# A change to a kernel

A Trainium2 kernel in raw Bass. Each change is traced through the code before it is run; then its result is given, and at the end why.

## The kernel

This version passes the check below. Parts that the changes do not touch are left out, as marked.

~~~python
import math
from contextlib import ExitStack
import numpy as np
import concourse.bass as bass
from concourse import mybir
F32 = mybir.dt.float32
BF16 = mybir.dt.bfloat16
I32 = mybir.dt.int32
ALU = mybir.AluOpType
ACT = mybir.ActivationFunctionType
AX = mybir.AxisListType
P = 128
T = 2048
E = 256
KT = E // P
NT = T // P
CH = 512
NC = T // CH
TPC = CH // P
H = 16
D0 = E // H
HP = H // KT
# ... lines 23 to 31 left out
def bc(ap, axis, n):
    a = ap.unsqueeze(axis)
    shape = list(a.shape)
    shape[axis] = n
    return a.broadcast_to(shape)
class Steps:
    def __init__(self, eng, sem):
        self.eng, self.sem, self.n = eng, sem, 0
# ... lines 40 to 45 left out
    def link(self, ins):
        self.mark(ins)
        self.sync()
def constants():
    f = np.float32
    c = {}
    i = np.arange(P)
    c["ident"] = np.eye(P, dtype=f)
    freq = (f(1.0 / 1024.0) ** np.linspace(0.0, 1.0, D0 // 4, dtype=f)).astype(f)
    freq = np.concatenate([freq, np.zeros(D0 // 4, f)])
    th = np.arange(T, dtype=f)[:, None] * freq[None, :]
    cos, sin = np.cos(th).astype(f), np.sin(th).astype(f)
    rope = np.stack([np.concatenate([cos, cos], 1), np.concatenate([sin, -sin], 1)])
    c["rope0"] = np.ascontiguousarray(rope.reshape(2, NT, P, D0).transpose(2, 0, 1, 3))
    start = 2.0 ** (-2.0 ** (-(math.log2(H) - 3)))
    slopes = np.array([start * start ** h for h in range(H)], dtype=f)
    r = np.exp(-slopes.astype(np.float64)).astype(f).astype(np.float64)
    diff = i[None, :] - i[:, None]
    c["dmask"] = np.where(diff[:, None, :] >= 0, r[None, :, None] ** np.maximum(diff, 0)[:, None, :], 0.0).astype(f)
    c["kdecay"] = (r[None, :] ** (P - 1.0 - i[:, None])).astype(f)
    heads = (np.arange(E) // D0).reshape(KT, P).T
    c["qdecay"] = (r[heads][:, :, None] ** (i[None, None, :] + 1.0)).astype(f)
    c["chunkdecay"] = (r[heads] ** float(P)).astype(f)
    c["headmask"] = (i[:, None] // D0 == np.arange(HP)[None, :]).astype(f)
    c["blockdiag"] = (i[:, None] // D0 == i[None, :] // D0).astype(f)
    neg = f(-1e30)
    c["mask_q"] = np.where(i[None, :] <= i[:, None], f(0), neg)
    c["mask_k"] = np.where(i[:, None] <= i[None, :], f(0), neg)
    back = i[:, None] + P - np.arange(2 * P)[None, :]
    c["mask_w"] = np.where((back >= 0) & (back < WIN3), f(0), neg)
    h = np.ones((1, 1), f)
    while h.shape[0] < P:
        h = np.block([[h, h], [h, -h]])
    c["hadamard"] = h.astype(f)
    c["group64"] = (i[:, None] // 64 == i[None, :] // 64).astype(f)
    den = np.zeros((P, P), f)
    den[(i // 32) * 32 + D0, i] = 1.0
    c["sumrow"] = den
    inv = (1.0 / 10000.0 ** (np.arange(0, 64, 2, dtype=f) / f(64))).astype(f)
    ang = np.arange(T, dtype=f)[:, None] * inv[None, :]
    cos, sin = np.cos(ang).astype(f), np.sin(ang).astype(f)
    rope = np.stack([np.concatenate([cos, cos], 1), np.concatenate([-sin, sin], 1)])
    c["rope3"] = np.ascontiguousarray(rope.reshape(2, NT, P, 64).transpose(2, 0, 1, 3))
    return c
def setup(nc, ctx):
# ... lines 91 to 94 left out
    def sem(name):
        if name not in sems:
            sems[name] = ctx.enter_context(nc.semaphore(name))
        return sems[name]
    k.sem = sem
    k.X = sb("X", [P, NT, E])
    k.XT = sb("XT", [P, KT, T])
    k.ident = sb("ident", [P, P])
    k.identb = sb("identb", [P, P], BF16)
# ... lines 104 to 111 left out
    k.PS = ctx.enter_context(nc.psum_tensor("PS", [P, 8, CH], F32))
    k.f_ready, k.r_done = sem("chunk_out_ready"), sem("residual_summed")
    k.ve_done, k.rstd_done = sem("variance_ready"), sem("rstd_ready")
    k.xn_done, k.tr_done, k.xt_done = sem("x_normed"), sem("x_transposed"), sem("xt_ready")
# ... lines 116 to 130 left out
def tail_pe(k, pe, n, c, bank=T_BANK):
    if n >= NC:
        pe.wait_ge(k.xn_done, n - NC + 1)
    if n >= 1:
        pe.wait_ge(k.xt_done, n)
    for kt in range(KT):
# ... lines 137 to 140 left out
def tail_act(k, act, n, c, bank=T_BANK):
    act.wait_ge(k.tr_done, n + 1)
    act.activation(k.XT[:, :, CH * c:CH * (c + 1)], k.PS[:, bank:bank + 2, :], ACT.Copy).then_inc(k.xt_done, 1)
# ... lines 144 to 146 left out
def tail_dve(k, dve, st, n, c, row_scale=None):
# ... lines 148 to 159 left out
        last = dve.bn_stats(k.stats[:, j, :], k.R[:, j, :])
    st.link(last)
    for j in range(TPC):
        last = dve.bn_aggr(k.mv[:, j, :], k.stats[:, j, :])
    st.link(last)
    dve.tensor_scalar(k.ve[:, :], k.mv[:, :, 1], LN_EPS, None, ALU.add).then_inc(k.ve_done, 1)
    dve.wait_ge(k.rstd_done, n + 1)
    for j in range(TPC):
        last = dve.tensor_scalar(X[:, j, :], k.R[:, j, :], k.mv[:, j, 0:1], k.rstd[:, j:j + 1],
                                 ALU.subtract, ALU.mult)
    last.then_inc(k.xn_done, 1)
    dve.wait_ge(k.xn_done, n + 1)
def l0_alloc(k):
# ... lines 173 to 175 left out
    def take(shape, dt=F32):
        nonlocal o
        n = 1
        for s in shape[1:]:
            n *= s
        ap = v(o, shape, dt)
        o += n * (4 if dt == F32 else 2) // 4
        return ap
# ... lines 184 to 189 left out
    a.QB = take([P, 2, KT, HP, P])
# ... lines 191 to 194 left out
    a.rope = take([P, 2, NT, D0])
# ... lines 196 to 203 left out
    a.hmask = take([P, HP])
# ... lines 205 to 210 left out
    a.qk_mm, a.v_mm = s("l0_qk_projected"), s("l0_v_projected")
    a.rot, a.qk_free, a.y = s("l0_rotary_terms"), s("l0_qk_bank_free"), s("l0_rotated")
    a.v_ev, a.kd = s("l0_v_evacuated"), s("l0_k_decayed")
# ... lines 214 to 219 left out
def l0_sp(k, sp, I):
    a = k.l0
    for c in range(NC):
        sp.dma_start(k.X[:, TPC * c:TPC * (c + 1), :],
# ... lines 224 to 230 left out
    for dst, src in loads:
        sp.dma_start(dst, src).then_inc(a.ld, 16)
    a.nld = 16 * len(loads)
L0_LOADS = 16 * 13
def l0_pe(k, pe):
    a, PS = k.l0, k.PS
# ... lines 237 to 240 left out
    pe.wait_ge(k.xt_done, NC)
    def project(t):
        b = 2 * (t % 2)
        if t >= 2:
            pe.wait_ge(a.rot, t - 1)
        for kt in range(KT):
            last = pe.matmul(PS[:, b, :], k.XT[:, kt, P * t:P * (t + 1)], a.wqk[:, kt, :],
                             start=kt == 0, stop=kt == KT - 1)
        last.then_inc(a.qk_mm, 1)
        if t >= 2:
            pe.wait_ge(a.v_ev, t - 1)
        for kt in range(KT):
            last = pe.matmul(PS[:, b + 1, 0:E], k.XT[:, kt, P * t:P * (t + 1)], a.wv[:, kt, :],
                             start=kt == 0, stop=kt == KT - 1)
        last.then_inc(a.v_mm, 1)
    def turn(t):
        pe.wait_ge(a.y, t + 1)
        if t >= 2:
            pe.wait_ge(a.kT_ev, t - 1)
        for j in range(4):
            last = pe.transpose(PS[:, 4 + t % 2, P * j:P * (j + 1)], a.QK[:, t % 2, P * j:P * (j + 1)], k.ident[:, :])
        last.then_inc(a.qkT, 1)
    for t in range(NT):
        project(t)
        if t >= 1:
            turn(t - 1)
    turn(NT - 1)
    pe.wait_ge(a.kT_ev, NT)
    pe.wait_ge(a.qT_ev, NT)
    pe.wait_ge(a.v_ev, NT)
# ... lines 271 to 280 left out
    def v_of(t, kt):
        pieces = a.VM[:, t, :, :, :].rearrange("p g u (w d) -> p g (u w) d", d=D0)
        return pieces[:, HP // 2 * kt:HP // 2 * (kt + 1), 0:4:3, :]
    def out(t):
# ... lines 285 to 291 left out
        for kt in range(KT):
            pe.matmul(O[:, kt, :], a.KV[:, kt, :], a.QD[:, t, kt, :], start=True, stop=False)
            pe.wait_ge(a.at, 4 * t + 2 * kt + 2)
            for h in range(HP):
                g = 32 * (h // 2)
                last = pe.matmul(O[g:g + 32, kt, :], a.VM[:, t, (HP * kt + h) // 2, h % 2, :],
                                 a.AT[:, t % 2, HP * kt + h, :], start=False, stop=h % 2 == 1)
        last.then_inc(a.o, 1)
        for kt in range(KT):
# ... lines 301 to 305 left out
        for kt in range(KT):
# ... lines 307 to 330 left out
def l0_act(k, act, st):
    a, PS = k.l0, k.PS
# ... lines 333 to 335 left out
    for t in range(NT):
        act.wait_ge(a.v_mm, t + 1)
        b = 2 * (t % 2) + 1
        v4 = PS[:, b, 0:E].rearrange("p (g u d) -> p g u d", u=2, d=D0)
        act.activation(a.VM[:, t, :, 0, 0:D0], v4[:, :, 0, :], ACT.Copy)
        act.activation(a.VM[:, t, :, 1, D0:2 * D0], v4[:, :, 1, :], ACT.Copy).then_inc(a.v_ev, 1)
        act.wait_ge(a.qkT, t + 1)
        act.activation(a.QT[:, t, :, :], PS[:, 4 + t % 2, 0:E].rearrange("p (h i) -> p h i", h=KT), ACT.Copy)
        act.activation(a.KTr[:, t, :, :], PS[:, 4 + t % 2, E:2 * E].rearrange("p (h i) -> p h i", h=KT),
                       ACT.Copy).then_inc(a.kT_ev, 1)
    for t in range(NT):
        act.wait_ge(a.o, t + 1)
        O = PS[:, 4 + t % 2, 0:E].rearrange("p (h i) -> p h i", h=KT)
        act.activation(a.QT[:, t, :, :], O, ACT.Copy).then_inc(a.o_ev, 1)
# ... lines 350 to 354 left out
def l0_pool(k, pool, st):
# ... lines 356 to 361 left out
    st.link(pool.tensor_copy(k.identb[:, :], k.ident[:, :]))
    for t in range(NT):
# ... lines 364 to 369 left out
        pool.tensor_tensor(a.KD[:, t, :].rearrange("p (h d) -> p h d", h=H),
                           a.QK[:, t % 2, E:2 * E].rearrange("p (h d) -> p h d", h=H),
                           bc(a.kdecay, 2, D0), ALU.mult).then_inc(a.kd, 1)
    for t in range(NT):
# ... lines 374 to 376 left out
        for kt in range(KT):
            last = pool.tensor_tensor(a.QB[:, t % 2, kt, :, :], bc(a.QT[:, t, kt, :], 1, HP), bc(a.hmask, 2, P), ALU.mult)
# ... lines 379 to 383 left out
def l0_dve(k, dve, st):
    a, PS = k.l0, k.PS
    dve.wait_ge(a.ld, L0_LOADS)
    for kt in range(KT):
        last = dve.tensor_scalar(a.wo[:, kt, :], a.wo[:, kt, :], a.rmsw[:, kt:kt + 1], None, ALU.mult)
# ... lines 389 to 393 left out
    for t in range(NT):
# ... lines 395 to 398 left out
        h3 = lambda ap: ap.rearrange("p (h d) -> p h d", d=D0)
        x, t1, q = h3(PS[:, 2 * (t % 2), :]), h3(a.T1[:, t % 2, :]), h3(a.QK[:, t % 2, :])
        cos, sin = a.rope[:, 0, t, :], a.rope[:, 1, t, :]
        half = D0 // 2
        dve.tensor_tensor(t1, x, bc(cos, 1, 2 * H), ALU.mult)
        dve.tensor_tensor(q[:, :, 0:half], x[:, :, half:D0], bc(sin[:, 0:half], 1, 2 * H), ALU.mult)
        dve.tensor_tensor(q[:, :, half:D0], x[:, :, 0:half], bc(sin[:, half:D0], 1, 2 * H), ALU.mult).then_inc(a.rot, 1)
# ... lines 406 to 418 left out
    for t in range(NT):
# ... lines 420 to 422 left out
        st.link(dve.tensor_tensor(a.KVn, PS[:, 6, 0:E].rearrange("p (h i) -> p h i", h=KT), bc(a.bdiag, 1, KT), ALU.mult))
        for kt in range(KT):
# ... lines 425 to 432 left out
        tail_dve(k, dve, st, c, c, row_scale=a.rs)
# ... lines 434 to 442 left out
def add_bias(k, pool, s, bias, sem):
    for c in range(NC):
        pool.wait_ge(k.tr_done, NC * s + c + 1)
        X = k.X[:, TPC * c:TPC * (c + 1), :]
        pool.tensor_tensor(X, X, bc(bias, 1, TPC), ALU.add).then_inc(sem, 1)
def l0f_alloc(k):
# ... lines 449 to 454 left out
    a.bias = k.view(o + 1792, [P, E])
# ... lines 456 to 458 left out
def l0f_sp(k, sp, I):
    a = k.l0f
    sp.dma_start(a.w, I["L0_ffn_weight"].rearrange("(t p) e -> p t e", p=P)).then_inc(a.ld, 16)
    sp.dma_start(a.bias, I["L0_ffn_bias"].partition_broadcast(P)).then_inc(a.ld, 16)
def l0f_pe(k, pe):
    a = k.l0f
    pe.wait_ge(a.absd, 1)
    for kt in range(KT):
        last = pe.matmul(k.PS[:, 0, 0:E], k.ones[:, :], a.abs[:, kt, :], start=kt == 0, stop=kt == KT - 1)
    last.then_inc(a.sum, 1)
    pe.wait_ge(a.bwd, 1)
    def main(c):
        pe.wait_ge(k.xt_done, NC + c + 1)
        for j in range(TPC):
            t = TPC * c + j
            for kt in range(KT):
                last = pe.matmul(f_tile(k, j), k.XT[:, kt, P * t:P * (t + 1)], a.bw[:, kt, :],
# ... lines 476 to 484 left out
def l0f_pool(k, pool, st):
    a = k.l0f
    pool.wait_ge(a.ld, 32)
    add_bias(k, pool, 1, a.bias, a.biased)
    for c in range(NC):
        tail_pool(k, pool, st, NC + c)
def l0f_dve(k, dve, st):
    a = k.l0f
    dve.wait_ge(a.ld, 32)
    st.link(dve.tensor_scalar(a.bw, a.w, 0.0, 2.0, ALU.is_ge, ALU.mult))
    st.link(dve.tensor_scalar(a.bw, a.bw, -1.0, None, ALU.add))
    dve.wait_ge(a.sum, 1)
    st.link(dve.tensor_scalar(a.alpha, k.PS[:, 0, 0:E], 1.0 / E, None, ALU.mult))
    st.link(dve.tensor_tensor(a.bw, a.bw, bc(a.alpha, 1, KT), ALU.mult))
    st.link(dve.tensor_tensor(a.bw, a.bw, a.w, ALU.subtract))
    dve.tensor_tensor(a.bw, a.bw, a.w, ALU.add).then_inc(a.bwd, 1)
    for c in range(NC):
        dve.wait_ge(a.biased, c + 1)
        tail_dve(k, dve, st, NC + c, c)
# ... lines 504 to 510 stand in the diff
    o = 0
    def take(shape, dt=F32):
        nonlocal o
        n = 1
        for s in shape[1:]:
            n *= s
        ap = v(o, shape, dt)
        o += n * (4 if dt == F32 else 2) // 4
        return ap
# ... lines 520 to 526 stand in the diff
    a.mk = take([P, P])
# ... lines 528 to 545 stand in the diff
    a.ld = k.sem("l1_ld")
# ... lines 547 to 560 stand in the diff
    a.mtr = k.sem("l1_mtr")
    a.mt = k.sem("l1_mt")
    a.mrow = k.sem("l1_mrow")
    a.s2 = k.sem("l1_s2")
    a.e2 = k.sem("l1_e2")
    a.pv = k.sem("l1_pv")
    a.ot = k.sem("l1_ot")
    a.dn = k.sem("l1_dn")
    a.rd = k.sem("l1_rd")
    a.an = k.sem("l1_an")
    a.biased = k.sem("l1_biased")
    a.masks = k.sem("l1_masks")
def l1_sp(k, sp, I):
# ... lines 574 to 587 stand in the diff
def l1_units():
    for t in range(NT):
        nk = t // TPC + 1
        nh = {1: 4, 2: 2}.get(nk, 1)
        for h in range(0, H, nh):
            yield t, h, nh, nk, P * (t % TPC + 1)
def l1_blocks():
    for c in range(NC):
        for g in range(H // 4):
            for j in range(TPC * (c + 1)):
                yield c, g, j, P * max(0, j - TPC * c)
def l1_pe(k, pe):
# ... lines 600 to 638 stand in the diff
                w = CH if kc < nk - 1 else n
                last = pe.matmul(flat[:, o:o + w], a.QS[0:SROWS, h0 + i, P * t:P * (t + 1)],
                                 a.KS[0:SROWS, CH * kc:CH * kc + w], start=True, stop=kc < nk - 1)
            last = pe.matmul(flat[:, o + n - P:o + n], k.identb[:, :], a.mqb, start=False, stop=True)
        last.then_inc(a.s1, 1)
    pe.wait_ge(a.m1, u + 1)
    pe.wait_ge(a.mp, 1)
    for t in range(NT):
        last = pe.transpose(PSb[0:MROWS * H, t // 8, P * (t % 8):P * (t % 8) + P],
                            a.Mp[:, t, :, :].rearrange("p a h -> p (a h)"), k.identb[:, :])
# ... lines 649 to 651 left out
    rows = SROWS + MROWS
    blocks = list(l1_blocks())
    def score(n):
        c, g, j, lo = blocks[n]
        for half in range(2):
# ... lines 657 to 659 left out
            for i in range(2):
                b = 2 * (u % 3) + i
                q = a.QS[0:rows, 4 * g + 2 * half + i, CH * c + lo:CH * (c + 1)]
                last = pe.matmul(PS[:, b, lo:CH], a.KS[0:rows, P * j:P * (j + 1)], q, start=True, stop=j < TPC * c)
                if j >= TPC * c:
                    last = pe.matmul(PS[:, b, lo:lo + P], k.identb[:, :], a.mkb, start=False, stop=True)
            last.then_inc(a.s2, 1)
    def value(n):
# ... lines 668 to 672 left out
        for r in range(4):
            last = pe.matmul(PS[32 * r:32 * r + 32, 6 + G % 2, lo:CH], a.VX[:, j, :], a.PB[:, n % 3, r, lo:CH],
# ... lines 675 to 693 left out
        for j in range(TPC):
            t = TPC * c + j
            for g in range(4):
                last = pe.matmul(f_tile(k, j), a.AN[:, g, P * t:P * (t + 1)], a.wo[:, g, :], start=g == 0, stop=g == 3)
        return last
    chunks_pe(k, pe, 2, main)
def l1_act(k, act, st):
# ... lines 701 to 725 stand in the diff
        G = 4 * c + g
        for half in range(2):
            u = 2 * n + half
            act.wait_ge(a.s2, u + 1)
            if n >= 3:
                act.wait_ge(a.pv, n - 2)
            b = 2 * (u % 3)
            act.activation(a.PB[:, n % 3, 2 * half:2 * half + 2, lo:CH], PS[:, b:b + 2, lo:CH], ACT.Exp,
                           scale=D0 ** -0.5).then_inc(a.e2, 1)
    for c in range(NC):
        tail_act(k, act, 3 * NC + c, c)
def l1_pool(k, pool, st):
    a = k.l1
    pool.wait_ge(k.xt_done, 2 * NC)
    pool.memset(a.wo, 0.0)
    pool.memset(a.VX[:, :, D0:D0 + 1], 1.0)
    st.link(pool.memset(a.VX[:, :, D0 + 1:32], 0.0))
# ... lines 743 to 756 stand in the diff
        c, g = G // 4, G % 4
        pool.tensor_tensor(a.AN[:, g, CH * c:CH * (c + 1)], a.OT[:, G % 2, :], a.RD[:, G % 2, :], ALU.mult).then_inc(a.an, 1)
    for c in range(NC):
# ... lines 760 to 793 stand in the diff
        o = 2048 * (u % 2)
        keys = CH * (nk - 1) + n
        src = flat[:, o:o + nh * nk * CH].rearrange("p (h n) -> p h n", h=nh)[:, :, 0:keys]
        dve.tensor_reduce(a.M[:, t, h0:h0 + nh], src, AX.X, ALU.max).then_inc(a.m1, 1)
    dve.wait_ge(a.m1, u + 1)
    st.link(dve.tensor_scalar(a.M, a.M, -1.0, None, ALU.mult))
    st.link(dve.tensor_copy(a.Mp[:, :, 0, :], a.M))
    st.link(dve.tensor_tensor(a.Mr, a.M, a.Mp[:, :, 0, :], ALU.subtract))
    st.link(dve.tensor_copy(a.Mp[:, :, 1, :], a.Mr))
    dve.tensor_tensor(a.Mp[:, :, 2, :], a.Mr, a.Mp[:, :, 1, :], ALU.subtract).then_inc(a.mp, 1)
# ... lines 804 to 821 left out
def glu_pe(k, pe, a, s, down_ready):
    PS = k.PS
    def up(c):
        pe.wait_ge(k.xt_done, NC * s + c + 1)
        for it in range(HT):
# ... lines 827 to 829 left out
            for kt in range(KT):
                last = pe.matmul(PS[:, n % 2, :], a.gate[:, kt, P * it:P * (it + 1)], k.XT[:, kt, CH * c:CH * (c + 1)],
# ... lines 832 to 835 left out
            for kt in range(KT):
                last = pe.matmul(PS[:, 2 + n % 2, :], a.up[:, kt, P * it:P * (it + 1)], k.XT[:, kt, CH * c:CH * (c + 1)],
# ... lines 838 to 855 left out
        for it in range(HT):
# ... lines 857 to 867 left out
        for it in range(HT):
# ... lines 869 to 902 left out
def l1f_sp(k, sp, I):
    a = k.l1f
    sp.wait_ge(k.f_ready, 2 * NC + 1)
    r = lambda ap: ap.rearrange("(t p) e -> p t e", p=P)
    for dst, src in [(a.raw[:, 0, :, :], r(I["L1_ffn_W_up"])), (a.raw[:, 1, :, :], r(I["L1_ffn_W_gate"])),
                     (a.rawd, r(I["L1_ffn_W_down"])),
                     (a.sc, I["L1_ffn_Wscale_ug"].rearrange("(a i) -> a i", a=2).partition_broadcast(P)),
                     (a.scd, I["L1_ffn_Wscale_dp"].partition_broadcast(P)), (a.su, I["L1_ffn_SU_ug"]),
                     (a.sud, I["L1_ffn_SU_dp"]), (a.had, I["hadamard"])]:
        sp.dma_start(dst, src).then_inc(a.ld, 16)
def l1f_pe(k, pe):
    a, PS = k.l1f, k.PS
# ... lines 915 to 931 left out
def l1f_pool(k, pool, st):
# ... lines 933 to 935 left out
    src, dst = a.rawd, a.bfd
    for m in (4, 2, 1):
        x = src.rearrange("p (q u m) e -> p q u m e", u=2, m=m)
        y = dst.rearrange("p (q u m) e -> p q u m e", u=2, m=m)
        for q in range(4 // m):
            pool.tensor_tensor(y[:, q, 0, :, :], x[:, q, 0, :, :], x[:, q, 1, :, :], ALU.add)
            last = pool.tensor_tensor(y[:, q, 1, :, :], x[:, q, 0, :, :], x[:, q, 1, :, :], ALU.subtract)
        if m > 1:
            st.link(last)
        src, dst = dst, src
# ... lines 946 to 948 left out
def l1f_dve(k, dve, st):
    a, PS = k.l1f, k.PS
    dve.wait_ge(a.ld, 16 * 8)
    for m in range(2):
        dve.tensor_tensor(a.bf[:, m, 0, :], a.raw[:, m, 0, :], a.raw[:, m, 1, :], ALU.add)
        dve.tensor_tensor(a.bf[:, m, 1, :], a.raw[:, m, 0, :], a.raw[:, m, 1, :], ALU.subtract).then_inc(a.bf_s, 1)
    dve.tensor_scalar(a.su, a.su, 1.0 / math.sqrt(E), None, ALU.mult)
    st.link(dve.tensor_scalar(a.sud, a.sud, 1.0 / math.sqrt(HID), None, ALU.mult))
    for m, w in enumerate((a.up, a.gate)):
        for n in range(4):
            dve.wait_ge(a.hmm, 4 * m + n + 1)
            cols = slice(CH * (n % 2), CH * (n % 2) + CH)
            dve.scalar_tensor_tensor(w[:, n // 2, cols], PS[:, n, :], a.su[:, n // 2:n // 2 + 1], a.sc[:, m, cols],
# ... lines 962 to 972 left out
    def take(shape, dt=F32):
        nonlocal o
        n = 1
        for s in shape[1:]:
            n *= s
        ap = k.view(o, shape, dt)
        o += n
        return ap
# ... lines 981 to 1006 left out
def l2_sp(k, sp, I):
    a = k.l2
    sp.wait_ge(a.z, 1)
    r = lambda ap: ap.rearrange("(t p) e -> p t e", p=P)
    for dst, src in [(a.wu, r(I["L2_attn_Wu"])), (a.wv, r(I["L2_attn_Wv"])), (a.wg1, r(I["L2_attn_Wg1"])),
# ... lines 1012 to 1014 left out
        sp.dma_start(dst, src).then_inc(a.ld, 16)
def l2_pe(k, pe):
    a, PS = k.l2, k.PS
    pe.wait_ge(a.ld, 16 * 10)
    def front(c):
        pe.wait_ge(k.xt_done, NC * 4 + c + 1)
        X = lambda kt: k.XT[:, kt, CH * c:CH * (c + 1)]
        if c >= 1:
            pe.wait_ge(a.hs_s, c)
        for kt in range(KT):
# ... lines 1025 to 1057 left out
def l2_act(k, act, st):
    a, PS = k.l2, k.PS
    act.wait_ge(a.ld, 16 * 10)
    for c in range(NC):
# ... lines 1062 to 1064 left out
        act.activation(a.hs[0:64, :], PS[0:64, 0, :], ACT.Relu, bias=a.bg1[0:64, :]).then_inc(a.hs_s, 1)
        for r in range(KT):
# ... lines 1067 to 1070 left out
            act.activation(a.G[:, n % 2, :], PS[:, 1, :], ACT.Sigmoid, bias=a.bg2[:, r:r + 1]).then_inc(a.g_s, 1)
# ... lines 1072 to 1085 left out
def l2_dve(k, dve, st):
    a, PS = k.l2, k.PS
    dve.wait_ge(a.ld, 16 * 10)
    def front(c):
# ... lines 1090 to 1105 left out
        dve.wait_ge(k.xt_done, NC * 4 + min(c + 2, NC))
        t0 = CH * c
        for kt in range(KT):
            x = k.XT[:, kt, :]
            y = a.CT[:, c % 2, kt, :]
            lo, hi = (1 if c == 0 else 0), (CH - 1 if c == NC - 1 else CH)
            st.link(dve.tensor_scalar(y, x[:, t0:t0 + CH], a.cw[:, kt, 1:2], a.cb[:, kt:kt + 1], ALU.mult, ALU.add))
            st.link(dve.scalar_tensor_tensor(y[:, lo:], x[:, t0 + lo - 1:t0 + CH - 1], a.cw[:, kt, 0:1], y[:, lo:],
                                             ALU.mult, ALU.add))
            last = dve.scalar_tensor_tensor(y[:, 0:hi], x[:, t0 + 1:t0 + hi + 1], a.cw[:, kt, 2:3], y[:, 0:hi],
# ... lines 1116 to 1122 left out
EPS_F32 = float(np.finfo(np.float32).eps)
def l2f_alloc(k):
# ... lines 1125 to 1148 left out
    a.mm = k.sem("l2f_mm")
# ... lines 1150 to 1155 left out
def l2f_sp(k, sp, I):
    a = k.l2f
    sp.wait_ge(k.xt_done, NC * 5)
    r = lambda ap: ap.rearrange("(t p) e -> p t e", p=P)
    sp.dma_start(a.w[:, 0, :].rearrange("p (t e) -> p t e", t=KT), r(I["L2_ffn_W_fc"])).then_inc(a.ld, 16)
    sp.dma_start(a.w[:, 1, :].rearrange("p (t e) -> p t e", t=HT), r(I["L2_ffn_W_proj"])).then_inc(a.ld, 16)
    sp.wait_ge(k.xt_done, NC * 6)
    sp.dma_start(a.g64, I["group64"]).then_inc(a.ld, 16)
def l2f_pe(k, pe):
    a, PS = k.l2f, k.PS
# ... lines 1166 to 1174 left out
    def up(c):
        pe.wait_ge(k.xt_done, NC * 5 + c + 1)
        for it in range(HT):
# ... lines 1178 to 1180 left out
            for kt in range(KT):
                last = pe.matmul(PS[:, n % 2, :], a.up[:, kt, P * it:P * (it + 1)], k.XT[:, kt, CH * c:CH * (c + 1)],
                                 start=kt == 0, stop=kt == KT - 1)
            last.then_inc(a.mm, 1)
# ... lines 1185 to 1204 left out
def l2f_act(k, act, st):
    a = k.l2f
    act.wait_ge(a.ld, 48)
    for m in range(2):
        act.activation(a.wb[:, m, :], a.w[:, m, :], ACT.Copy).then_inc(a.wb_s, 1)
        act.wait_ge(a.wb_s, m + 1)
        act.activation(a.ab[:, m, :], a.wb[:, m, :], ACT.Abs).then_inc(a.ab_s, 1)
    for c in range(NC):
        for it in range(HT):
            n = HT * c + it
            act.wait_ge(a.mm, n + 1)
# ... lines 1216 to 1222 left out
def l2f_pool(k, pool, st):
    a = k.l2f
    def squares(c):
        if c >= 2:
            pool.wait_ge(a.ssq, c - 1)
        for it in range(HT):
            pool.wait_ge(a.h_s, HT * c + it + 1)
            h, acc = a.h[:, c % 2, it, :], a.acc[:, c % 2, :]
            if it == 0:
                last = pool.tensor_tensor(acc, h, h, ALU.mult)
                st.link(last)
            else:
                st.link(pool.tensor_tensor(a.sq, h, h, ALU.mult))
                st.link(pool.tensor_tensor(acc, acc, a.sq, ALU.add))
# ... lines 1237 to 1246 left out
def l2f_dve(k, dve, st):
    a, PS = k.l2f, k.PS
    dve.wait_ge(a.ld, 48)
    def ternary(m):
# ... lines 1251 to 1256 left out
        st.link(dve.tensor_scalar(a.thr, a.sc[:, m, :], 257.0 / 512, None, ALU.mult))
        st.link(dve.scalar_tensor_tensor(a.neg, a.thr, -1.0, a.wb[:, m, :], ALU.mult, ALU.is_gt))
        st.link(dve.tensor_tensor(a.thr, a.wb[:, m, :], a.thr, ALU.is_gt))
        st.link(dve.tensor_tensor(a.thr, a.thr, a.neg, ALU.subtract))
        st.link(dve.tensor_tensor(a.thr, a.thr, a.sc[:, m, :], ALU.mult))
        st.link(dve.tensor_tensor(a.thr, a.thr, a.w[:, m, :], ALU.subtract))
# ... lines 1263 to 1267 left out
        for it in range(HT):
# ... lines 1269 to 1288 left out
    def take(shape, dt=F32):
        nonlocal o
        n = 1
        for s in shape[1:]:
            n *= s
        ap = k.view(o, shape, dt)
        o += n * (2 if dt == BF16 else 4) // 4
        return ap
    a.W12 = take([P, H, E])
    a.qc = take([P, T])
    a.KT = take([P, T])
# ... lines 1300 to 1366 left out
def l3_sp(k, sp, I):
    a = k.l3
    sp.wait_ge(a.wz, 1)
    r = lambda ap: ap.rearrange("(t p) e -> p t e", p=P)
    loads = [(a.wup[0:QC3, :], I["L3_attn_wq_up"]), (a.w1, I["L3_attn_out_w1"]),
             (a.w2, I["L3_attn_out_w2"].rearrange("(g t p) e -> p g t e", p=P, t=KT)),
             (a.wc, r(I["L3_attn_wq_comp"])), (a.wkv[:, :, 0:D3], r(I["L3_attn_wk"])), (a.wkv[:, :, D3:], r(I["L3_attn_wv"])),
             (a.rope, I["rope3"]), (a.sink, I["L3_attn_sink_logit"].partition_broadcast(P)), (a.mask, I["mask_w"]),
             (a.nw[:, 0:1], I["L3_attn_q_norm_w"]), (a.nw[:, 1:2], I["L3_attn_k_norm_w"])]
    for dst, src in loads:
        sp.dma_start(dst, src).then_inc(a.ld, 16)
L3_LOADS = 16 * 11
L3_UNITS = H // 2
def l3_pe(k, pe):
    a, PS = k.l3, k.PS
    pe.wait_ge(a.ld, L3_LOADS)
    pe.wait_ge(k.xt_done, NC * 7)
# ... lines 1384 to 1394 left out
    def keys(c):
        for j in range(TPC):
            t = TPC * c + j
            for kt in range(KT):
                last = pe.matmul(PS[:, 6 + j // 2, E * (j % 2):E * (j % 2) + E], k.XT[:, kt, P * t:P * (t + 1)],
                                 a.wkv[:, kt, :], start=kt == 0, stop=kt == KT - 1)
        last.then_inc(a.kv_mm, 1)
        for kt in range(KT):
            last = pe.matmul(PS[0:QC3, 0, :], a.wc[:, kt, :], k.XT[:, kt, CH * c:CH * (c + 1)],
# ... lines 1404 to 1410 left out
    def project(t):
        for b in range(4):
            n = 4 * t + b
            if n >= 3:
                pe.wait_ge(a.q_ev, n - 2)
            pe.matmul(PS[:, n % 3, :], a.qc[:, P * t:P * (t + 1)], a.wup[:, CH * b:CH * (b + 1)],
                      start=True, stop=True).then_inc(a.q_mm, 1)
    def turn(t):
        pe.wait_ge(a.q_add, t + 1)
        for b in range(4):
            m = 4 * t + b
            if m >= 2:
                pe.wait_ge(a.qt_d if m % 2 else a.qt_a, m // 2)
            for i in range(4):
                last = pe.transpose(PS[:, 6 if m % 2 else 3, P * i:P * (i + 1)], a.Q[:, t % 2, 4 * b + i, :], k.ident[:, :])
            last.then_inc(a.q_tr, 1)
    def scores(n):
# ... lines 1428 to 1432 left out
        pe.matmul(S[:, :, lo:], k.identb[:, :], bc(a.maskb[:, lo:], 1, 2), start=True, stop=False)
# ... lines 1434 to 1465 left out
    for c in range(NC):
# ... lines 1467 to 1475 left out
        for j in range(TPC):
            project(TPC * c + j)
            if j >= 1:
                turn(TPC * c + j - 1)
            if j == 1:
                turn_keys(c)
        turn(TPC * c + TPC - 1)
# ... lines 1483 to 1492 left out
        for n in range(n0, n1):
# ... lines 1494 to 1498 left out
            if n % L3_UNITS == 1 and n > n0 + 2:
                if n // L3_UNITS == TPC * c + 1:
                    pe.wait_ge(k.xt_done, NC * 7 + c)
# ... lines 1502 to 1505 left out
def l3_act(k, act, st):
    a, PS = k.l3, k.PS
    for n in range(H // 2):
        act.wait_ge(a.w12_mm, n + 1)
        act.activation(a.W12[:, 2 * n:2 * n + 2, :], PS[:, n % 4, :].rearrange("p (i e) -> p i e", i=2), ACT.Copy)\
           .then_inc(a.w12_ev, 1)
    act.wait_ge(a.prep, 1)
    for c in range(NC):
        act.wait_ge(a.kv_mm, c + 1)
        kv = PS[:, 6:8, :].rearrange("p b (j e) -> p (b j) e", e=E)
        act.activation(a.Kb, kv[:, :, 0:D3], ACT.Copy)
        act.activation(a.V[:, TPC * c:TPC * (c + 1), :], kv[:, :, D3:], ACT.Copy).then_inc(a.kv_ev, 1)
        act.wait_ge(a.qc_mm, c + 1)
        act.activation(a.qc[0:QC3, CH * c:CH * (c + 1)], PS[0:QC3, 0, :], ACT.Copy).then_inc(a.qc_ev, 1)
# ... lines 1520 to 1524 left out
        def keys_out():
            act.wait_ge(a.k_tr, c + 1)
            act.activation(a.KT[:, CH * c:CH * (c + 1)], PS[:, 7, :], ACT.Copy, scale=a.wkq).then_inc(a.k_t, 1)
        def project(t):
            if t >= 2:
                act.wait_ge(a.q_tr, 4 * (t - 1))
                act.wait_ge(a.q_sq, t - 1)
            for b in range(4):
                n = 4 * t + b
                act.wait_ge(a.q_mm, n + 1)
                act.activation(a.Q[:, t % 2, 4 * b:4 * b + 4, :], PS[:, n % 3, :].rearrange("p (h d) -> p h d", h=4),
                               ACT.Copy).then_inc(a.q_ev, 1)
# ... lines 1537 to 1542 left out
        def turned(t):
            for b in (0, 2):
                act.wait_ge(a.q_tr, 4 * t + b + 1)
                act.activation(a.QT[:, t % TPC, 4 * b:4 * b + 4, :], PS[:, 3, :].rearrange("p (h i) -> p h i", h=4),
                               ACT.Copy).then_inc(a.qt_a, 1)
        for j in range(TPC):
# ... lines 1549 to 1551 left out
            project(t)
# ... lines 1553 to 1560 left out
        def exps(n):
# ... lines 1562 to 1567 left out
            for i in range(2):
                h = 2 * q + i
                last = act.activation(a.Pr[:, n % 3, i, lo:], S[:, i, lo:], ACT.Exp, bias=a.NM[:, t, h:h + 1],
# ... lines 1571 to 1574 left out
        def probs_out(n):
            if n % 2 == 0:
# ... lines 1577 to 1580 left out
                act.activation(a.PT[:, n % 3, b0:, :, :],
                               PS[:, 3, :].rearrange("p (b i q) -> p b i q", b=2, i=2)[:, b0:, :, :], ACT.Copy)\
                   .then_inc(a.pt_a, 1)
        def values(n):
            if n % 2:
# ... lines 1586 to 1592 left out
                act.activation(a.AT[:, t % 2, 2 * q - 2:2 * q + 2, :], PS[:, 7, :].rearrange("p (h i) -> p h i", h=4),
                               ACT.Copy).then_inc(a.o_ev, 1)
# ... lines 1595 to 1605 left out
def l3_pool(k, pool, st):
    a = k.l3
    pool.wait_ge(k.xt_done, NC * 6)
    pool.memset(a.wup, 0.0).then_inc(a.wz, 1)
def l3_pool_main(k, pool, st):
    a = k.l3
    pool.wait_ge(k.xt_done, NC * 7)
# ... lines 1613 to 1617 left out
    st.link(pool.tensor_copy(a.maskb, a.mask))
# ... lines 1619 to 1637 left out
def l3_dve(k, dve, st):
    a, PS = k.l3, k.PS
# ... lines 1640 to 1646 left out
    for c in range(NC):
        dve.wait_ge(a.kv_ev, c + 1)
        tiles = slice(TPC * c, TPC * (c + 1))
        rotate(a.Kb, a.rope[:, 0, tiles, :], a.rope[:, 1, tiles, :], a.k_rot)
        dve.wait_ge(a.k_sq, c + 1)
        st.link(dve.tensor_reduce(a.rk[:, tiles], a.SQ[:, 0:TPC, :], AX.X, ALU.add))
        dve.tensor_scalar(a.rk[:, tiles], a.rk[:, tiles], 1.0 / D3, 1e-6, ALU.mult, ALU.add).then_inc(a.k_ms, 1)
        dve.wait_ge(a.k_rs, c + 1)
        dve.tensor_tensor(a.Kb, a.Kb, bc(a.rk[:, tiles], 2, D3), ALU.mult).then_inc(a.k_n, 1)
# ... lines 1656 to 1660 left out
        for j in range(TPC):
# ... lines 1662 to 1667 left out
            rotate(a.Q[:, t % 2, :, :], bc(a.rope[:, 0, t, :], 1, H), bc(a.rope[:, 1, t, :], 1, H), a.q_rot)
            dve.wait_ge(a.q_sq, t + 1)
            st.link(dve.tensor_reduce(a.rq[:, t, :], a.SQ, AX.X, ALU.add))
# ... lines 1671 to 1675 left out
        def maxima(n):
            t, q = n // L3_UNITS, n % L3_UNITS
            lo = P if t == 0 else P - WIN3
            hs = slice(2 * q, 2 * q + 2)
            dve.wait_ge(a.s, n + 1)
            S = PS[:, n % 3, :].rearrange("p (i n) -> p i n", i=2)
            st.link(dve.tensor_reduce(a.NM[:, t, hs], S[:, :, lo:], AX.X, ALU.max))
            st.link(dve.tensor_tensor(a.NM[:, t, hs], a.NM[:, t, hs], a.rq[:, t, hs], ALU.mult))
            dve.scalar_tensor_tensor(a.NM[:, t, hs], a.NM[:, t, hs], -1.0, a.nsink[:, hs], ALU.mult, ALU.min)\
               .then_inc(a.nm, 1)
        def normalise(n):
            t, q = n // L3_UNITS, n % L3_UNITS
            lo = P if t == 0 else P - WIN3
            hs = slice(2 * q, 2 * q + 2)
            dve.wait_ge(a.es, n + 1)
            st.link(dve.tensor_tensor(a.L[:, t, hs], a.L[:, t, hs], a.ES[:, t, hs], ALU.add))
            st.link(dve.reciprocal(a.L[:, t, hs], a.L[:, t, hs]))
# ... lines 1693 to 1727 left out
def l3f_sp(k, sp, I):
    a = k.l3f
    sp.wait_ge(k.f_ready, NC * 7)
    r = lambda ap: ap.rearrange("(t p) e -> p t e", p=P)
    for dst, src in [(a.ri[:, 1, :, :], r(I["L3_ffn_gate_w"])), (a.ri[:, 0, :, :], r(I["L3_ffn_up_w"])),
                     (a.sc[:, 0, :], I["L3_ffn_up_scale"].partition_broadcast(P)),
                     (a.sc[:, 1, :], I["L3_ffn_gate_scale"].partition_broadcast(P)),
                     (a.rd, r(I["L3_ffn_down_w"])), (a.scd, I["L3_ffn_down_scale"].partition_broadcast(P))]:
        sp.dma_start(dst, src).then_inc(a.ld, 16)
def l3f_pe(k, pe):
    a = k.l3f
    pe.wait_ge(a.w, 2)
    pe.wait_ge(k.xt_done, NC * 8)
# ... lines 1741 to 1746 left out
def l3f_dve(k, dve, st):
    a = k.l3f
    dve.wait_ge(a.ld, 16 * 6)
    for m, w in ((1, a.gate), (0, a.up)):
        dve.scalar_tensor_tensor(w, a.ri[:, m, :, :], -128.0, bc(a.sc[:, m, :], 1, KT), ALU.add, ALU.mult).then_inc(a.w, 1)
    dve.scalar_tensor_tensor(a.down, a.rd, -128.0, bc(a.scd, 1, HT), ALU.add, ALU.mult).then_inc(a.w, 1)
# ... lines 1753 to 1759 left out
    ("l2f", l2f_alloc, l2f_sp, l2f_pe, l2f_act, l2f_pool, l2f_dve),
    ("l3", l3_alloc, l3_sp, l3_pe, l3_act, l3_pool_main, l3_dve),
    ("l3f", l3f_alloc, l3f_sp, l3f_pe, l3f_act, l3f_pool, l3f_dve),
]
TRANSPOSED = ["L0_ffn_weight", "L1_ffn_W_up", "L1_ffn_W_gate", "L1_ffn_W_down",
              "L2_attn_Wu", "L2_attn_Wv", "L2_attn_Wg1", "L2_attn_Wg2",
              "L2_ffn_W_fc", "L2_ffn_W_proj", "L3_ffn_gate_w", "L3_ffn_up_w", "L3_ffn_down_w"]
# ... lines 1767 to 1773 stand in the diff
def cols(v):
    return np.ascontiguousarray(np.reshape(v, (-1, P)).T)
def host_inputs(inputs):
    d = {n: np.ascontiguousarray(inputs[n]) for n in DATA}
    for n in COLS:
        d[n] = cols(inputs[n])
    for n in TRANSPOSED:
        d[n] = np.ascontiguousarray(np.transpose(inputs[n]))
# ... lines 1782 to 1787 stand in the diff
    with ExitStack() as ctx:
        k = setup(nc, ctx)
        L = LAYERS[:upto]
        for l in L:
            l[1](k)
        stored = k.sem("stored")
        block = ctx.enter_context(nc.Block())
        @block.sync
        def _(sp):
            for l in L:
                l[2](k, sp, I)
            for c in range(NC):
                sp.wait_ge(k.xn_done, NC * (len(L) - 1) + c + 1)
                sp.dma_start(out[0, CH * c:CH * (c + 1), :].rearrange("(j p) e -> p j e", p=P),
                             k.X[:, TPC * c:TPC * (c + 1), :]).then_inc(stored, 16)
            sp.wait_ge(stored, 16 * NC)
# ... lines 1804 to 1824 left out
def kernel(**inputs):
# ... lines 1826 to 1828 left out
    arrays = {f"in_{n}": a for n, a in host_inputs(inputs).items()}
    I = {n[3:]: nc.dram_tensor(n, a.shape, mybir.dt.from_np(a.dtype), kind="ExternalInput").ap()
         for n, a in arrays.items()}
# ... lines 1832 to 1835 left out
~~~

## The check

Each version is built for the chip and then run in the instruction-level simulator with its race detector on. The run must end, and the outputs must be finite and agree with the reference within bounds. A version can fail by a data race, a semaphore race, a deadlock, NaN or inf, wrong values, a read of memory that it has not written, or a refusal by the build. The simulator fills memory that was never written with NaN and refuses most reads of bytes that still belong to an earlier tile.

## Change 1, to the kernel above

~~~diff
--- before.py
+++ after.py
@@ -504,7 +504,9 @@
 PARTS = 6
 SROWS = PARTS * D0
 MROWS = 3
-QK1 = E + D0
+QK1 = E + P
+QKV1 = QK1 + D0
+SPLIT_DMAS = 2 * PARTS + PARTS
 def l1_alloc(k):
     k.l1 = a = Names()
     v = k.view
@@ -520,7 +522,8 @@
     a.QS = take([P, H, T], BF16)
     a.KS = take([P, T], BF16)
     a.VX = take([P, NT, 32])
-    a.w = take([P, KT, E + 2 * D0])
+    a.w = take([P, KT, QKV1])
+    a.wk = take([P, KT, D0])
     a.wo = take([P, H // 4, E])
     a.bias = take([P, E])
     a.mq = take([P, P])
@@ -528,18 +531,15 @@
     a.mqb = take([P, P], BF16)
     a.mkb = take([P, P], BF16)
     a.sumrow = take([P, P])
-    a.x32 = take([P, 2, QK1])
-    a.hb = take([P, 2, QK1], BF16)
-    a.mb = take([P, 2, QK1], BF16)
-    a.lb = take([P, 2, QK1], BF16)
-    a.r1 = take([P, QK1])
-    a.tm = take([P, 2, H + 1, PARTS, D0], BF16)
     a.M = take([P, NT, H])
     a.Mr = take([P, NT, H])
     a.Mp = take([P, NT, MROWS, H], BF16)
     a.MT = take([P, T], BF16)
     a.PB = take([P, 3, 4, CH])
+    parts_at = o
     a.AN = take([P, H // 4, T])
+    a.hb, a.mb, a.lb = (v(parts_at + 3 * CH * i, [P, 2, 3, CH], BF16) for i in range(3))
+    a.r1 = v(parts_at + 9 * CH, [P, 3, CH])
     a.OT = take([P, 2, CH])
     a.RD = take([P, 2, CH])
     s = k.sem
@@ -547,14 +547,10 @@
     a.ldo = k.sem("l1_ldo")
     a.z = k.sem("l1_z")
     a.mm = k.sem("l1_mm")
-    a.x32s = k.sem("l1_x32s")
-    a.split = k.sem("l1_split")
-    a.tm_a = k.sem("l1_tm_a")
-    a.tm_p = k.sem("l1_tm_p")
-    a.tm_d = k.sem("l1_tm_d")
-    a.tr = k.sem("l1_tr")
-    a.evA = k.sem("l1_evA")
-    a.evD = k.sem("l1_evD")
+    a.wk_s = k.sem("l1_wk_repeated")
+    a.v_mm, a.v_ev = k.sem("l1_v_projected"), k.sem("l1_v_evacuated")
+    a.hi, a.res, a.mid, a.low = (k.sem("l1_" + n) for n in ("high_part", "residual", "middle_part", "low_part"))
+    a.stack = k.sem("l1_parts_stacked")
     a.s1 = k.sem("l1_s1")
     a.m1 = k.sem("l1_m1")
     a.mp = k.sem("l1_mp")
@@ -574,14 +570,29 @@
     a = k.l1
     sp.wait_ge(k.xt_done, 2 * NC)
     w = lambda n: I[n].rearrange("(t p) e -> p t e", p=P)
-    for dst, src in [(a.w[:, :, 0:E], w("L1_attn_Wq")), (a.w[:, :, E:QK1], w("L1_attn_Wk")),
-                     (a.w[:, :, QK1:QK1 + D0], w("L1_attn_Wv")), (a.bias, I["L1_attn_bo"].partition_broadcast(P)),
+    for dst, src in [(a.w[:, :, 0:E], w("L1_attn_Wq")), (a.wk, w("L1_attn_Wk")),
+                     (a.w[:, :, QK1:QKV1], w("L1_attn_Wv")), (a.bias, I["L1_attn_bo"].partition_broadcast(P)),
                      (a.mq, I["mask_q"]), (a.mk, I["mask_k"]), (a.sumrow, I["sumrow"])]:
         sp.dma_start(dst, src).then_inc(a.ld, 16)
     sp.wait_ge(a.z, 1)
     wo = I["L1_attn_Wo"].rearrange("(g r d) e -> r d g e", r=4, d=D0)
     for r in range(4):
         sp.dma_start(a.wo[32 * r:32 * r + D0, :, :], wo[r]).then_inc(a.ldo, 16)
+    def stack(c, part, rows_q, rows_k):
+        cols = slice(CH * c, CH * (c + 1))
+        for p in rows_q:
+            for m in range(2):
+                sp.dma_start(a.QS[D0 * p:D0 * (p + 1), HP * m:HP * (m + 1), cols],
+                             part[:, c % 2, m, :]).then_inc(a.stack, 16)
+        for p in rows_k:
+            sp.dma_start(a.KS[D0 * p:D0 * (p + 1), cols], part[0:D0, c % 2, 2, :]).then_inc(a.stack, 16)
+    for c in range(NC):
+        sp.wait_ge(a.hi, c + 1)
+        stack(c, a.hb, (0, 1, 2), (0, 3, 5))
+        sp.wait_ge(a.mid, c + 1)
+        stack(c, a.mb, (3, 4), (1, 4))
+        sp.wait_ge(a.low, c + 1)
+        stack(c, a.lb, (5,), (2,))
     sp.wait_ge(a.mt, 1)
     for p in range(MROWS):
         sp.dma_start(a.QS[SROWS + p:SROWS + p + 1, :, :], a.MT[H * p:H * (p + 1), :]).then_inc(a.mrow, 16)
@@ -600,39 +611,35 @@
     a, PS = k.l1, k.PS
     PSb = PS[:, :, :].bitcast(BF16)
     pe.wait_ge(a.ld, 16 * 7)
-    def project(t):
-        pe.wait_ge(k.xt_done, 2 * NC + t // TPC + 1)
-        if t >= 2:
-            pe.wait_ge(a.x32s, t - 1)
-        for kt in range(KT):
-            last = pe.matmul(PS[:, t % 2, 0:QK1 + D0], k.XT[:, kt, P * t:P * (t + 1)], a.w[:, kt, :],
-                             start=kt == 0, stop=kt == KT - 1)
+    pe.wait_ge(a.wk_s, 1)
+    def project(c):
+        pe.wait_ge(k.xt_done, 2 * NC + c + 1)
+        if c >= 2:
+            pe.wait_ge(a.res, c - 1)
+            pe.wait_ge(a.v_ev, c - 1)
+        for m in range(3):
+            for kt in range(KT):
+                last = pe.matmul(PS[:, 3 * (c % 2) + m, :], a.w[:, kt, P * m:P * (m + 1)], k.XT[:, kt, CH * c:CH * (c + 1)],
+                                 start=kt == 0, stop=kt == KT - 1)
         last.then_inc(a.mm, 1)
-    def turn(t):
-        pe.wait_ge(a.tm_a, t + 1)
-        pe.wait_ge(a.tm_p, t + 1)
-        pe.wait_ge(a.tm_d, t + 1)
-        if t >= 2:
-            pe.wait_ge(a.evA, t - 1)
-            pe.wait_ge(a.evD, t - 1)
-        b = 2 + 3 * (t % 2)
-        for h in range(H + 1):
-            last = pe.transpose(PSb[0:SROWS, b + h // 8, P * (h % 8):P * (h % 8) + P],
-                                a.tm[:, t % 2, h, :, :].rearrange("p a d -> p (a d)"), k.identb[:, :])
-        last.then_inc(a.tr, 1)
-    for t in range(NT):
-        project(t)
-        if t >= 1:
-            turn(t - 1)
-    turn(NT - 1)
-    pe.wait_ge(a.evA, NT)
-    pe.wait_ge(a.evD, NT)
-    pe.wait_ge(a.x32s, NT)
+        pe.wait_ge(k.xt_done, 3 * NC)
+        for j in range(TPC):
+            t = TPC * c + j
+            for kt in range(KT):
+                last = pe.matmul(PS[:, 6 + c % 2, D0 * j:D0 * (j + 1)], k.XT[:, kt, P * t:P * (t + 1)], a.w[:, kt, QK1:],
+                                 start=kt == 0, stop=kt == KT - 1)
+        last.then_inc(a.v_mm, 1)
+    for c in range(NC):
+        project(c)
+    pe.wait_ge(a.res, NC)
+    pe.wait_ge(a.v_ev, NC)
     pe.wait_ge(a.masks, 2)
     flat = PS[:, :, :].rearrange("p b n -> p (b n)")
     for u, (t, h0, nh, nk, n) in enumerate(l1_units()):
         if u >= 2:
             pe.wait_ge(a.m1, u - 1)
+        if t % TPC == 0 and h0 == 0:
+            pe.wait_ge(a.stack, 16 * SPLIT_DMAS * (t // TPC + 1))
         for i in range(nh):
             for kc in range(nk):
                 o = 2048 * (u % 2) + CH * (nk * i + kc)
@@ -701,25 +708,18 @@
     a, PS = k.l1, k.PS
     PSb = PS[:, :, :].bitcast(BF16)
     act.wait_ge(a.z, 1)
-    def evac(t):
-        act.wait_ge(a.tr, t + 1)
-        b = 2 + 3 * (t % 2)
-        act.activation(a.QS[0:SROWS, 0:8, P * t:P * (t + 1)], PSb[0:SROWS, b, :].rearrange("p (h i) -> p h i", h=8),
-                       ACT.Copy).then_inc(a.evA, 1)
-    for t in range(NT):
-        act.wait_ge(a.mm, t + 1)
-        if t >= 2:
-            act.wait_ge(a.split, t - 1)
-        act.activation(a.VX[:, t, 0:D0], PS[:, t % 2, QK1:QK1 + D0], ACT.Copy)
-        act.activation(a.x32[:, t % 2, :], PS[:, t % 2, 0:QK1], ACT.Copy).then_inc(a.x32s, 1)
-        act.wait_ge(a.split, t + 1)
-        if t >= 2:
-            act.wait_ge(a.tr, t - 1)
-        h = a.hb[:, t % 2, 0:E].rearrange("p (h d) -> p h d", h=H)
-        act.activation(a.tm[:, t % 2, 0:H, 0:3, :], bc(h, 2, 3), ACT.Copy).then_inc(a.tm_a, 1)
-        if t >= 1:
-            evac(t - 1)
-    evac(NT - 1)
+    def middle(c):
+        act.wait_ge(a.res, c + 1)
+        act.activation(a.mb[:, c % 2, :, :], a.r1, ACT.Copy).then_inc(a.mid, 1)
+    for c in range(NC):
+        act.wait_ge(a.mm, c + 1)
+        if c >= 2:
+            act.wait_ge(a.stack, 16 * SPLIT_DMAS * (c - 1))
+        act.activation(a.hb[:, c % 2, :, :], PS[:, 3 * (c % 2):3 * (c % 2) + 3, :], ACT.Copy).then_inc(a.hi, 1)
+        act.wait_ge(a.v_mm, c + 1)
+        act.activation(a.VX[:, TPC * c:TPC * (c + 1), 0:D0],
+                       PS[:, 6 + c % 2, 0:TPC * D0].rearrange("p (j d) -> p j d", d=D0), ACT.Copy).then_inc(a.v_ev, 1)
+        middle(c)
     act.wait_ge(a.mtr, 1)
     act.activation(a.MT[0:MROWS * H, :], PSb[0:MROWS * H, 0:2, :].rearrange("p b n -> p (b n)"), ACT.Copy).then_inc(a.mt, 1)
     for n, (c, g, j, lo) in enumerate(l1_blocks()):
@@ -743,14 +743,11 @@
     pool.memset(a.KS[SROWS:SROWS + MROWS, :], 1.0).then_inc(a.z, 1)
     pool.wait_ge(a.z, 1)
     pool.wait_ge(a.ld, 16 * 7)
+    for kt in range(KT):
+        last = pool.tensor_copy(a.w[:, kt, E:QK1].rearrange("p (n d) -> p n d", d=D0), bc(a.wk[:, kt, :], 1, P // D0))
+    last.then_inc(a.wk_s, 1)
     pool.tensor_copy(a.mqb, a.mq).then_inc(a.masks, 1)
     pool.tensor_copy(a.mkb, a.mk).then_inc(a.masks, 1)
-    for t in range(NT):
-        pool.wait_ge(a.split, t + 1)
-        if t >= 2:
-            pool.wait_ge(a.tr, t - 1)
-        m = a.mb[:, t % 2, 0:E].rearrange("p (h d) -> p h d", h=H)
-        pool.tensor_copy(a.tm[:, t % 2, 0:H, 3:5, :], bc(m, 2, 2)).then_inc(a.tm_p, 1)
     add_bias(k, pool, 2, a.bias, a.biased)
     for G in range(4 * NC):
         pool.wait_ge(a.rd, G + 1)
@@ -760,34 +757,15 @@
         tail_pool(k, pool, st, 2 * NC + c)
 def l1_dve(k, dve, st):
     a, PS = k.l1, k.PS
-    PSb = PS[:, :, :].bitcast(BF16)
     dve.wait_ge(a.z, 1)
-    def evac(t):
-        dve.wait_ge(a.tr, t + 1)
-        b = 2 + 3 * (t % 2)
-        dve.tensor_copy(a.QS[0:SROWS, 8:16, P * t:P * (t + 1)], PSb[0:SROWS, b + 1, :].rearrange("p (h i) -> p h i", h=8))
-        dve.tensor_copy(a.KS[0:SROWS, P * t:P * (t + 1)], PSb[0:SROWS, b + 2, 0:P]).then_inc(a.evD, 1)
-    for t in range(NT):
-        i = t % 2
-        dve.wait_ge(a.x32s, t + 1)
-        if t >= 2:
-            dve.wait_ge(a.tm_a, t - 1)
-            dve.wait_ge(a.tm_p, t - 1)
-        st.link(dve.tensor_copy(a.hb[:, i, :], a.x32[:, i, :]))
-        st.link(dve.tensor_tensor(a.r1, a.x32[:, i, :], a.hb[:, i, :], ALU.subtract))
-        st.link(dve.tensor_copy(a.mb[:, i, :], a.r1))
-        dve.tensor_tensor(a.lb[:, i, :], a.r1, a.mb[:, i, :], ALU.subtract).then_inc(a.split, 1)
-        dve.wait_ge(a.split, t + 1)
-        if t >= 2:
-            dve.wait_ge(a.tr, t - 1)
-        dve.tensor_copy(a.tm[:, i, 0:H, 5, :], a.lb[:, i, 0:E].rearrange("p (h d) -> p h d", h=H))
-        dve.tensor_copy(a.tm[:, i, H, 0:4:3, :], bc(a.hb[:, i, E:QK1], 1, 2))
-        dve.tensor_copy(a.tm[:, i, H, 5, :], a.hb[:, i, E:QK1])
-        dve.tensor_copy(a.tm[:, i, H, 1:5:3, :], bc(a.mb[:, i, E:QK1], 1, 2))
-        dve.tensor_copy(a.tm[:, i, H, 2, :], a.lb[:, i, E:QK1]).then_inc(a.tm_d, 1)
-        if t >= 1:
-            evac(t - 1)
-    evac(NT - 1)
+    for c in range(NC):
+        dve.wait_ge(a.hi, c + 1)
+        if c >= 1:
+            dve.wait_ge(a.mid, c)
+            dve.wait_ge(a.low, c)
+        dve.tensor_tensor(a.r1, PS[:, 3 * (c % 2):3 * (c % 2) + 3, :], a.hb[:, c % 2, :, :], ALU.subtract).then_inc(a.res, 1)
+        dve.wait_ge(a.mid, c + 1)
+        dve.tensor_tensor(a.lb[:, c % 2, :, :], a.r1, a.mb[:, c % 2, :, :], ALU.subtract).then_inc(a.low, 1)
     flat = PS[:, :, :].rearrange("p b n -> p (b n)")
     for u, (t, h0, nh, nk, n) in enumerate(l1_units()):
         dve.wait_ge(a.s1, u + 1)
@@ -1767,7 +1745,7 @@
 COLS = ["L0_attn_rms_w", "L1_ffn_SU_ug", "L1_ffn_SU_dp", "L2_attn_conv_b", "L2_attn_bu", "L2_attn_bv", "L2_attn_bg2",
         "L3_attn_q_norm_w", "L3_attn_k_norm_w"]
 DATA = ["L0_attn_x", "L0_attn_Wq", "L0_attn_Wk", "L0_attn_Wv", "L0_attn_Wo", "L0_ffn_bias",
-        "L1_attn_Wq", "L1_attn_Wk", "L1_attn_Wv", "L1_attn_Wo", "L1_attn_bo",
+        "L1_attn_Wk", "L1_attn_Wv", "L1_attn_Wo", "L1_attn_bo",
         "L1_ffn_Wscale_ug", "L1_ffn_Wscale_dp", "L2_attn_bg1",
         "L3_attn_wq_up", "L3_attn_out_w2", "L3_attn_wq_comp", "L3_attn_wk", "L3_attn_wv", "L3_attn_sink_logit",
         "L3_ffn_gate_scale", "L3_ffn_up_scale", "L3_ffn_down_scale"]
@@ -1782,6 +1760,8 @@
     d["L2_attn_conv_w"] = np.ascontiguousarray(np.reshape(inputs["L2_attn_conv_w"], (KT, P, 3)).transpose(1, 0, 2))
     w1 = np.reshape(inputs["L3_attn_out_w1"], (4, CH, KT, P))
     d["L3_attn_out_w1"] = np.ascontiguousarray(w1.transpose(3, 2, 0, 1))
+    wq = np.reshape(inputs["L1_attn_Wq"], (E, KT, HP, D0))
+    d["L1_attn_Wq"] = np.ascontiguousarray(wq.transpose(0, 1, 3, 2)).reshape(E, E)
     d.update(constants())
     return d
 def build(nc, I, out, upto=8):
~~~

### Trace

1. Hunks in order.
- Constants: QK1 becomes 384, QKV1 400, SPLIT_DMAS 18.
- Alloc: `a.w` widens to 400 columns per kt and `a.wk` is new. `x32` and `tm` go. `hb`, `mb`, `lb` and `r1` become views over `AN`.
- Semaphores: `wk_s`, `v_mm`, `v_ev`, `hi`, `res`, `mid`, `low` and `stack` replace the old eight.
- SP: Wk goes to `a.wk`, and 18 DMAs per chunk build QS and KS.
- PE: transposed projection into banks 3*(c%2)+m, V into bank 6+c%2, and a `stack` wait at the first unit of each chunk.
- ACT: writes `hb`, `VX`, `mb`.
- Pool: repeats wk and loses the `tm` copies.
- DVE: writes `r1` and `lb`.
- Host: Wq columns permuted.

2. Space. `w` plus `wk` grow by 224 + 32 = 256 words. Removed are 544 + 816 + 272 + 1632 = 3264 words, so the total shrinks. Each part holds 2*3*512 bf16 = 1536 words = 3*CH. `r1` ends at 12*CH = 6144 words, inside AN's 8192. The arena start and `l0f_alloc`'s offset are left out, so a shifted overlap with layer 0's buffers cannot be judged.

3. Are the row contents right? Wq reshaped (E, 2, 8, 16) and transposed puts column 128m + 8d + h at head 8m+h, dim d. The projection therefore gives partition 8d+h. The DMA pairs destination [16, 8, 512] in (d, h, t) order with source [128, 512] in (8d+h, t) order. The flat orders agree, and dim 0 alone steps partitions on both sides. K columns repeat as 16n+d, and `part[0:D0, c % 2, 2, :]` takes n = 0, so rows are d. Query parts are h,h,h,m,m,l and key parts h,m,l,h,m,h, as the removed `tm` copies gave.

4. DMA count. Query copies are 2*(3+2+1) = 12 and key copies 3+2+1 = 6, so 18 per chunk and 288 counts. The last total is 1152, which equals 16*18*4. No wait exceeds what is issued.

5. Weights. Pool waits `ld` at 112, copies wk into `w[:, kt, E:QK1]`, and increments `wk_s` on the second copy. On a later Pool instruction's semaphore, is the first copy also complete? Each core serves its own partitions in turn, so the last copy's all-core completion comes after each core's first share. PE then waits `wk_s` 1. The V columns 384:400 arrive under `ld`.

6. PSUM. c=0 uses banks 0-2 and 6, c=1 banks 3-5 and 7, and c=2 returns to 0-2 after `res` 1 and `v_ev` 1. `res` 1 follows DVE's read, which itself waited `hi` 1 after ACT's read, so ACT and DVE do not read those banks together. In the V bank four 16-column groups run one after another, each closed before the next clears the bits. The last layer-0 tails: `pe.wait_ge(k.xt_done, 3 * NC)` precedes the first write to bank 6. T_BANK's value and `f_tile`'s banks are left out, so whether banks 0-2 meet the last tail read is not shown.

7. Does that 3*NC wait deadlock? `l0f_act` precedes `l1_act` in the ACT stream, and the transposes precede `l1_pe`. It needs nothing from layer 1.

8. Compute handshakes. c=0: mm 1, then hi 1, then DVE writes r1 and res 1; ACT copies v_ev 1, then mb and mid 1; DVE writes lb and low 1. c=1: DVE waits mid 1 and low 1 before overwriting `r1`. c=3 behaves alike. ACT never waits on something later in its own stream. Operands are legal: no DMA or Pool touches PSUM, and DVE has one PSUM input.

9. Reuse of the double buffer. At c=2 ACT runs `act.wait_ge(a.stack, 16 * SPLIT_DMAS * (c - 1))`, that is 288, then writes `hb` slot 0. The intended meaning is that chunk 0's 18 copies are over. Which increments exist by then? At c=1 ACT has no `stack` wait, so `hi` 2, `mid` 2 and `low` 2 follow freely. SP's stream waits only `hi`, `mid` and `low`, never `stack`, so it can issue all 18 chunk 1 copies while chunk 0's are in flight. Up to 576 counts can be posted.

10. Can chunk 1 meet the 288? Issue order on SP is not completion order. The Trainium skill's DMA page states that completion is not FIFO per issuing engine, and that two DMAs in flight sharing one semaphore can pass a wait early because the later one's engine completions fill the count. It asks for one semaphore per in-flight slot. If one `hb` copy of chunk 0 lags and one chunk 1 copy ends, the count is still 17 + 1 copies = 288. ACT then overwrites `hb[:, 0]` under a pending read.

11. Does another wait close it? Chunk 0's copies carry only `stack`, and PE's `res` and `v_ev` waits track compute engines. At c=3 the wait is 576, with chunk 2's `hi` copies already issuable: same gap. PE's wait of 288 before unit 0 is reached after `res` 4, when copies of all four chunks may be in flight; chunk 0's `lb` row in QS or KS could still be missing. Only the last wait, 1152, covers every issued copy and is sound. The older `ld` and `mrow` groups differ: the printed `ld` waits cover the whole group, and `ldo` is kept separate.

12. Late reuse. `AN` is first written after `rd`, hence after PE passed the 1152 wait, so the alias with `hb` to `r1` is closed. `VX` is covered by `v_ev` NC.

13. Weighing. Layout, counts, banks and compute order hold as far as printed. The fault is the shared `stack` semaphore with partial thresholds 288, 576 and 864. It is met first at ACT's c=2 wait, where increments of chunks 0 and 1 both count. The resulting data race on `hb` slot 0 is a consequence of that ambiguous wait. The forecast is a semaphore race; the remaining doubt is whether the check treats copies of one queue as finishing in order, in which case the version would likely pass.

Verdict before the run: it fails with a semaphore race (chance of passing: 37 in 100).

### Result

The version failed with a semaphore race.

~~~text
SemaphoreRace: Activation (I-8612) waits for semaphore $148 l1_parts_stacked >= 288, which can be met by SP (I-85) (incremented it to 16), SP (I-86) (incremented it to 32), SP (I-87) (incremented it to 48), SP (I-88) (incremented it to 64), SP (I-89) (incremented it to 80), SP (I-90) (incremented it to 96), SP (I-91) (incremented it to 112), SP (I-92) (incremented it to 128), SP (I-93) (incremented it to 144), SP (I-95) (incremented it to 160), SP (I-96) (incremented it to 176), SP (I-97) (incremented it to 192), SP (I-98) (incremented it to 208), SP (I-99) (incremented it to 224), SP (I-100) (incremented it to 240), SP (I-102) (incremented it to 256), SP (I-103) (incremented it to 272), SP (I-104) (incremented it to 288) and also by SP (I-90) (incremented it to 96), SP (I-91) (incremented it to 112), SP (I-92) (incremented it to 128), SP (I-93) (incremented it to 144), SP (I-95) (increm
~~~

## Trying a fix

Steps 9 and 10 found it. The Activation wait `l1_parts_stacked >= 288`, first met at c=2, can also count chunk 1's copies through the one `a.stack`; the message is cut. Each slot needs its own semaphore. Step 11's `pe.wait_ge(a.stack, ...)` has the same slip and is mended.

~~~diff
--- before.py
+++ after.py
@@ -551,5 +551,5 @@
     a.v_mm, a.v_ev = k.sem("l1_v_projected"), k.sem("l1_v_evacuated")
     a.hi, a.res, a.mid, a.low = (k.sem("l1_" + n) for n in ("high_part", "residual", "middle_part", "low_part"))
-    a.stack = k.sem("l1_parts_stacked")
+    a.stack = [k.sem("l1_parts_stacked_even"), k.sem("l1_parts_stacked_odd")]
     a.s1 = k.sem("l1_s1")
     a.m1 = k.sem("l1_m1")
@@ -584,7 +584,7 @@
             for m in range(2):
                 sp.dma_start(a.QS[D0 * p:D0 * (p + 1), HP * m:HP * (m + 1), cols],
-                             part[:, c % 2, m, :]).then_inc(a.stack, 16)
+                             part[:, c % 2, m, :]).then_inc(a.stack[c % 2], 16)
         for p in rows_k:
-            sp.dma_start(a.KS[D0 * p:D0 * (p + 1), cols], part[0:D0, c % 2, 2, :]).then_inc(a.stack, 16)
+            sp.dma_start(a.KS[D0 * p:D0 * (p + 1), cols], part[0:D0, c % 2, 2, :]).then_inc(a.stack[c % 2], 16)
     for c in range(NC):
         sp.wait_ge(a.hi, c + 1)
@@ -640,5 +640,5 @@
             pe.wait_ge(a.m1, u - 1)
         if t % TPC == 0 and h0 == 0:
-            pe.wait_ge(a.stack, 16 * SPLIT_DMAS * (t // TPC + 1))
+            pe.wait_ge(a.stack[t // TPC % 2], 16 * SPLIT_DMAS * (t // TPC // 2 + 1))
         for i in range(nh):
             for kc in range(nk):
@@ -715,5 +715,5 @@
         act.wait_ge(a.mm, c + 1)
         if c >= 2:
-            act.wait_ge(a.stack, 16 * SPLIT_DMAS * (c - 1))
+            act.wait_ge(a.stack[c % 2], 16 * SPLIT_DMAS * (c // 2))
         act.activation(a.hb[:, c % 2, :, :], PS[:, 3 * (c % 2):3 * (c % 2) + 3, :], ACT.Copy).then_inc(a.hi, 1)
         act.wait_ge(a.v_mm, c + 1)
~~~

Chunks 0 and 2 share one semaphore, 1 and 3 the other. SP issues chunk 2 only after `hi` 3, which follows ACT's wait for chunk 0's full 288. Those later increments therefore follow the counted ones, and PE's 288 is exact too; 576 is each total. One semaphore is added, against the 256 on the core, of which some are reserved. A hidden second fault could lie in the left-out arena offsets or PSUM banks, so some doubt remains. Chance of passing: 83 in 100.

The patched version passed the check.

The pass confirms that two semaphores, with ACT's and PE's waits adapted, remove the race; the patched version was not run on a chip. It is a cure: two chunks' copies may still be in flight together, and the price is one more semaphore. The change is kept whole. PE's hunk was not run alone. The doubt over the arena and the PSUM banks, which rests on left-out lines, raised no error.

## Why change 1 failed

The deciding rule is the simulator's: for a wait for at least a count of DMA increments, an increment that it did not count is safe only if ordered after the wait or after the counted increments. Chunk 1's copies were ordered after neither. Before the change the tile loop's handshakes, such as `split` and `tr`, were increments by compute engines, not DMAs. On a chip `hb` slot 0 may be overwritten under a pending read.

The trace in hindsight. The forecast was right, and steps 9 and 10 decided it. Recounted: 12 + 6 = 18 copies and 288 counts per chunk, 1152 in all; in the patched version each of the two semaphores ends at 576.

Step 13's doubt is settled: in judging this wait, the check does not take these copies of one queue as finishing in order. Steps 2 and 6 left the arena overlap, `T_BANK` and `f_tile` open on left-out lines; the run of the patched version reported nothing there.

To carry over. When copies for a double buffer share one semaphore across rounds, check for each partial wait whether the next round's increments are ordered after the wait or after the increments that it counts; if they are ordered after neither, the count does not say which round has landed. In the patched version chunk 2's copies may be issued before PE's wait for 288, and that is safe, because they follow chunk 0's 288.
